# Accumulating into the padded output tensor, PE warm-up matmuls, and a per-chunk lagged schedule for the expert down-projection

A Trainium2 kernel in raw Bass, reviewed for correctness before it was run.

## The reference

~~~python
import numpy as np
import jax
import jax.numpy as jnp
def _softmax(x, axis=-1):
    return jax.nn.softmax(x, axis=axis)
def _gelu(x):
    return jax.nn.gelu(x, approximate=True)
def _silu(x):
    return jax.nn.silu(x)
def _sigmoid(x):
    return jax.nn.sigmoid(x)
def _layernorm(x, axis=-1, eps=1e-05):
    m = jnp.mean(x, axis=axis, keepdims=True)
    v = jnp.var(x, axis=axis, keepdims=True)
    return (x - m) / jnp.sqrt(v + eps)
def _scatter_add(tgt, idx, src, axis=0):
    return tgt.at[idx].add(src)
def _segment_sum(src, seg, n):
    return jax.ops.segment_sum(src, seg, n)
kernel_name = 'mk_decoder_preln_d1_seqx_r8_36881b'
def setup_inputs(seed: int=0):
    np.random.seed(seed)
    _w = jnp.asarray
    def _rec_inputs():
        import jax
        import jax.numpy as jnp
        _rk = jax.random.key(seed)
        x = 0.0002417 + 0.9998 * jax.random.normal(jax.random.fold_in(_rk, 1), (8, 128, 128), jnp.float32)
        _lenS = 128 - jax.random.randint(jax.random.fold_in(_rk, 7), (8,), 0, max(1, 128 // 4) + 1, jnp.int32)
        _lenS2 = 77 - jax.random.randint(jax.random.fold_in(_rk, 8), (8,), 0, max(1, 77 // 4) + 1, jnp.int32)
        _ctx_1024P = jax.random.normal(jax.random.fold_in(_rk, 11), (8, 16, 128), jnp.float32)
        _ctx_1024c = jax.random.dirichlet(jax.random.fold_in(_rk, 511), 0.3 * jnp.ones((16,), jnp.float32), (8, 77))
        _ctx_1024t = jnp.einsum('bsk,bkd->bsd', _ctx_1024c, _ctx_1024P)
        _ctx_1024t = _ctx_1024t * jax.lax.rsqrt(jnp.mean(jnp.square(_ctx_1024t)) + 1e-12) * 0.953939
        ctx_1024 = 7.22013e-05 + 1.00017 * (_ctx_1024t + 0.3 * jax.random.normal(jax.random.fold_in(_rk, 611), (8, 77, 128), jnp.float32))
        return (x, ctx_1024)
    x, ctx_1024 = _rec_inputs()
    def _L0_attn_setup():
        import math
        import jax, jax.numpy as jnp
        import numpy as np
        B, C, D = (4, 256, 128)
        DQ = DV = 64
        H = 16
        key = jax.random.key(seed)
        kx, kq, kk, kv, kw = jax.random.split(key, 5)
        x = jax.random.normal(kx, (B, C, D), dtype=jnp.float32)
        Q = jax.random.normal(kq, (DQ, D, H), dtype=jnp.float32) / math.sqrt(D)
        K = jax.random.normal(kk, (DQ, D, H), dtype=jnp.float32) / math.sqrt(D)
        V = jax.random.normal(kv, (DV, D, H), dtype=jnp.float32) / math.sqrt(D)
        W = jax.random.normal(kw, (D, DV, H), dtype=jnp.float32) / math.sqrt(DV)
        return {'x': x, 'Q': Q, 'K': K, 'V': V, 'W': W}
    _L0_attn_all = _L0_attn_setup()
    _L0_attn_in = {k: v for k, v in _L0_attn_all.items() if k in ('Q', 'K', 'V', 'W')}
    del _L0_attn_all
    def _L0_xattn_setup():
        import jax, jax.numpy as jnp
        import numpy as np
        D_MODEL = 128
        B, S = (4, 256)
        key = jax.random.key(seed)
        ks = jax.random.split(key, 10)
        s = 1.0 / np.sqrt(D_MODEL)
        return {'k': jax.random.normal(ks[0], (B, S, D_MODEL), jnp.float32), 'v': jax.random.normal(ks[1], (B, S, D_MODEL), jnp.float32), 'q': jax.random.normal(ks[2], (B, S, D_MODEL), jnp.float32), 'Wk': jax.random.normal(ks[3], (D_MODEL, D_MODEL), jnp.float32) * s, 'Wv': jax.random.normal(ks[4], (D_MODEL, D_MODEL), jnp.float32) * s, 'bv': jnp.zeros((D_MODEL,), jnp.float32), 'Wq': jax.random.normal(ks[5], (D_MODEL, D_MODEL), jnp.float32) * s, 'bq': jnp.zeros((D_MODEL,), jnp.float32), 'Wo': jax.random.normal(ks[6], (D_MODEL, D_MODEL), jnp.float32) * s, 'bo': jnp.zeros((D_MODEL,), jnp.float32)}
    _L0_xattn_all = _L0_xattn_setup()
    _L0_xattn_in = {k: v for k, v in _L0_xattn_all.items() if k in ('Wk', 'Wv', 'bv', 'Wq', 'bq', 'Wo', 'bo')}
    del _L0_xattn_all
    def _L0_ffn_setup():
        import jax, jax.numpy as jnp
        import numpy as np
        TOP_K = 2
        CAPACITY_FACTOR = 1.25
        def _moe_forward(x, gate_w, wi_gate, wi_up, wo):
            B, S, D = x.shape
            E = wi_gate.shape[0]
            N = B * S
            capacity = max(int(N / E * CAPACITY_FACTOR), 1)
            x_flat = x.reshape(N, D)
            router_logits = x_flat @ gate_w.T
            router_probs = jax.nn.softmax(router_logits, axis=-1)
            top_k_probs, top_k_idx = jax.lax.top_k(router_probs, TOP_K)
            top_k_probs = top_k_probs / jnp.sum(top_k_probs, axis=-1, keepdims=True)
            out = jnp.zeros_like(x_flat)
            experts = jnp.arange(E, dtype=jnp.int32)
            for k in range(TOP_K):
                eid = top_k_idx[:, k]
                ew = top_k_probs[:, k]
                onehot = (eid[:, None] == experts[None, :]).astype(jnp.int32)
                pos_all = jnp.cumsum(onehot, axis=0) - 1
                pos = jnp.take_along_axis(pos_all, eid[:, None].astype(jnp.int32), axis=1)[:, 0]
                valid = pos < capacity
                pos_c = jnp.where(valid, pos, 0)
                disp = jnp.zeros((E, capacity, D), x_flat.dtype).at[eid, pos_c].add(jnp.where(valid[:, None], x_flat, 0.0))
                gate = jax.nn.silu(jnp.einsum('ecd,efd->ecf', disp, wi_gate))
                up = jnp.einsum('ecd,efd->ecf', disp, wi_up)
                expert_out = jnp.einsum('ecf,edf->ecd', gate * up, wo)
                tok_out = expert_out[eid, pos_c]
                out = out + jnp.where(valid[:, None], ew[:, None] * tok_out, 0.0)
            return out.reshape(B, S, D)
        key = jax.random.key(seed)
        k1, k2, k3, k4, k5 = jax.random.split(key, 5)
        B, S, D, F, E = (4, 256, 128, 512, 8)
        return {'x': jax.random.normal(k1, (B, S, D), dtype=jnp.float32), 'gate_w': jax.random.normal(k2, (E, D), dtype=jnp.float32) * 0.02, 'wi_gate': jax.random.normal(k3, (E, F, D), dtype=jnp.float32) * 0.02, 'wi_up': jax.random.normal(k4, (E, F, D), dtype=jnp.float32) * 0.02, 'wo': jax.random.normal(k5, (E, D, F), dtype=jnp.float32) * 0.02}
    _L0_ffn_all = _L0_ffn_setup()
    _L0_ffn_in = {k: v for k, v in _L0_ffn_all.items() if k in ('gate_w', 'wi_gate', 'wi_up', 'wo')}
    del _L0_ffn_all
    return {'x': x, 'ctx_1024': ctx_1024, 'L0_attn_Q': _L0_attn_in['Q'], 'L0_attn_K': _L0_attn_in['K'], 'L0_attn_V': _L0_attn_in['V'], 'L0_attn_W': _L0_attn_in['W'], 'L0_xattn_Wk': _L0_xattn_in['Wk'], 'L0_xattn_Wv': _L0_xattn_in['Wv'], 'L0_xattn_bv': _L0_xattn_in['bv'], 'L0_xattn_Wq': _L0_xattn_in['Wq'], 'L0_xattn_bq': _L0_xattn_in['bq'], 'L0_xattn_Wo': _L0_xattn_in['Wo'], 'L0_xattn_bo': _L0_xattn_in['bo'], 'L0_ffn_gate_w': _L0_ffn_in['gate_w'], 'L0_ffn_wi_gate': _L0_ffn_in['wi_gate'], 'L0_ffn_wi_up': _L0_ffn_in['wi_up'], 'L0_ffn_wo': _L0_ffn_in['wo']}
def reference(x, ctx_1024, L0_attn_Q, L0_attn_K, L0_attn_V, L0_attn_W, L0_xattn_Wk, L0_xattn_Wv, L0_xattn_bv, L0_xattn_Wq, L0_xattn_bq, L0_xattn_Wo, L0_xattn_bo, L0_ffn_gate_w, L0_ffn_wi_gate, L0_ffn_wi_up, L0_ffn_wo):
    import jax
    import jax.numpy as jnp
    def _L0_attn_ref(x, Q, K, V, W):
        import math
        import jax, jax.numpy as jnp
        import numpy as np
        B, C, D = (4, 256, 128)
        DQ = DV = 64
        H = 16
        d_query, d_embed, num_heads = Q.shape
        d_value = V.shape[0]
        sq = math.sqrt(d_query / d_embed)
        sv = math.sqrt(d_value / d_embed)
        q = jnp.einsum('qdh,bcd->bhcq', Q, x) * sq
        k = jnp.einsum('qdh,bcd->bhcq', K, x) * sq
        v = jnp.einsum('vdh,bcd->bhcv', V, x) * sv
        att = jnp.einsum('bhcq,bhCq->bhcC', q, k) / d_query
        T = x.shape[1]
        causal = jnp.arange(T)[:, None] >= jnp.arange(T)[None, :]
        att = jnp.where(causal, att, -jnp.inf)
        p = jax.nn.softmax(att, axis=-1)
        y = jnp.einsum('bhcC,bhCv->bhcv', p, v)
        z = jnp.einsum('dvh,bhcv->bcd', W, y) * (math.sqrt(d_embed / d_value) / num_heads)
        return z
    def _L0_xattn_ref(k, v, q, Wk, Wv, bv, Wq, bq, Wo, bo):
        import jax, jax.numpy as jnp
        import numpy as np
        D_MODEL = 128
        B, S = (4, 256)
        kp = jnp.einsum('bsd,ed->bse', k, Wk)
        vp = jnp.einsum('bsd,ed->bse', v, Wv) + bv
        qp = jnp.einsum('bsd,ed->bse', q, Wq) + bq
        scale = 1.0 / jnp.sqrt(jnp.float32(kp.shape[-1]))
        scores = jnp.einsum('bqd,bkd->bqk', qp, kp) * scale
        probs = jax.nn.softmax(scores, axis=-1)
        ctx = jnp.einsum('bqk,bkd->bqd', probs, vp)
        return jnp.einsum('bqd,ed->bqe', ctx, Wo) + bo
    def _L0_ffn_ref(x, gate_w, wi_gate, wi_up, wo):
        import jax, jax.numpy as jnp
        import numpy as np
        TOP_K = 2
        CAPACITY_FACTOR = 1.25
        def _moe_forward(x, gate_w, wi_gate, wi_up, wo):
            B, S, D = x.shape
            E = wi_gate.shape[0]
            N = B * S
            capacity = max(int(N / E * CAPACITY_FACTOR), 1)
            x_flat = x.reshape(N, D)
            router_logits = x_flat @ gate_w.T
            router_probs = jax.nn.softmax(router_logits, axis=-1)
            top_k_probs, top_k_idx = jax.lax.top_k(router_probs, TOP_K)
            top_k_probs = top_k_probs / jnp.sum(top_k_probs, axis=-1, keepdims=True)
            out = jnp.zeros_like(x_flat)
            experts = jnp.arange(E, dtype=jnp.int32)
            for k in range(TOP_K):
                eid = top_k_idx[:, k]
                ew = top_k_probs[:, k]
                onehot = (eid[:, None] == experts[None, :]).astype(jnp.int32)
                pos_all = jnp.cumsum(onehot, axis=0) - 1
                pos = jnp.take_along_axis(pos_all, eid[:, None].astype(jnp.int32), axis=1)[:, 0]
                valid = pos < capacity
                pos_c = jnp.where(valid, pos, 0)
                disp = jnp.zeros((E, capacity, D), x_flat.dtype).at[eid, pos_c].add(jnp.where(valid[:, None], x_flat, 0.0))
                gate = jax.nn.silu(jnp.einsum('ecd,efd->ecf', disp, wi_gate))
                up = jnp.einsum('ecd,efd->ecf', disp, wi_up)
                expert_out = jnp.einsum('ecf,edf->ecd', gate * up, wo)
                tok_out = expert_out[eid, pos_c]
                out = out + jnp.where(valid[:, None], ew[:, None] * tok_out, 0.0)
            return out.reshape(B, S, D)
        return _moe_forward(x, gate_w, wi_gate, wi_up, wo)
    x = x + _L0_attn_ref(_layernorm(x, axis=-1), L0_attn_Q, L0_attn_K, L0_attn_V, L0_attn_W)
    x = x + _L0_xattn_ref(ctx_1024, ctx_1024, _layernorm(x, axis=-1), L0_xattn_Wk, L0_xattn_Wv, L0_xattn_bv, L0_xattn_Wq, L0_xattn_bq, L0_xattn_Wo, L0_xattn_bo)
    x = x + _L0_ffn_ref(_layernorm(x, axis=-1), L0_ffn_gate_w, L0_ffn_wi_gate, L0_ffn_wi_up, L0_ffn_wo)
    return x
_drawn_inputs = setup_inputs
def setup_inputs(seed=0):
    import zlib
    import numpy as np
    out = dict(_drawn_inputs(seed))
    spreads = {'L0_xattn_bv': (0.0, 0.1), 'L0_xattn_bq': (0.0, 0.332), 'L0_xattn_bo': (0.0, 0.1)}
    factors = {'L0_attn_Q': 8.0,
     'L0_attn_K': 8.0,
     'L0_ffn_gate_w': 8.0,
     'L0_ffn_wi_gate': 8.0,
     'L0_ffn_wi_up': 8.0,
     'L0_ffn_wo': 8.0}
    for name, (base, spread) in spreads.items():
        noise = np.random.default_rng([zlib.crc32(name.encode()), seed]).standard_normal(out[name].shape)
        drawn = base * np.exp(spread * noise) if base else spread * noise
        out[name] = jnp.asarray(drawn.astype(out[name].dtype))
    for name, factor in factors.items():
        out[name] = (out[name] * factor).astype(out[name].dtype)
    return out
~~~

## The kernel before

This version passed the check below.

Parts that the change does not touch are left out, as marked.

~~~python
from contextlib import ExitStack
import concourse.bass as bass
from concourse import mybir
F32 = mybir.dt.float32
F32R = mybir.dt.float32r
BF16 = mybir.dt.bfloat16
I32 = mybir.dt.int32
U32 = mybir.dt.uint32
ALU = mybir.AluOpType
ACT = mybir.ActivationFunctionType
AX_X = mybir.AxisListType.X
def decoder_layer(nc, x, ctxT, q_w, k_w, v_w, w_w, wkT, wvT, bv, wq, bq, woT, bo, gate_wT,
                  wgT, wuT, wdT, out):
    B, T, D = x.shape
    H = 2 * q_w.shape[1]
    DQ = q_w.shape[0] // 2
    DV = v_w.shape[1] // H
    S2 = ctxT.shape[1] // B
    E, F = wgT.shape[1:]
    N = B * T
    CAP = max(int(N / E * 1.25), 1)
    NT = 3
    TILE = 2 * -(-CAP // NT)
    SLOTS = NT * TILE
    P = 128
    assert T == P and D == P and 2 * DV == P and 2 * DQ == P
    GH = 4
    NG = H // GH
    G = B * NG
    NP = H // 2
    FC = F // P
    assert TILE <= P
    ROW = D + 2
    EPS = 1e-5
    BIG = 1e30
    A_SCALE = -(DQ / D) / DQ
    Z_SCALE = (DV / D) ** 0.5 * (D / DV) ** 0.5 / H
    X_SCALE = -float(D) ** -0.5
    HALF = B * S2 // 2
    NV = 2
    VC = H * DV // NV
    TH = 2
    NJ = H // TH
    NTP = B // 2 * NJ
    TR = NJ + 2
    WR = 4
    LEAD = NG + 2
    disp = nc.dram_tensor("dispatched_rows", [E * SLOTS + 2 * B * P, ROW], F32).ap()
    acc = nc.dram_tensor("accumulated_out", [N + NT * P, D], F32).ap()
    with ExitStack() as ctx:
        def sb(name, shape, dt=F32):
            return ctx.enter_context(nc.sbuf_tensor(name, shape, dt))
        def sem(name):
            return ctx.enter_context(nc.semaphore(name))
        x2 = sb("x2", [P, B, D])
        bv_sb = sb("bv_sb", [P, 1])
        bq_sb = sb("bq_sb", [P, 1])
        gw_sb = sb("gw_sb", [P, E])
        gw_centred = sb("gw_centred", [P, E])
        w_raw = sb("w_raw", [P, 2, 3, F])
        w_hi = sb("w_hi", [P, WR, 3, F], F32R)
        w_lo = sb("w_lo", [P, WR, 3, F], F32R)
        ident = sb("ident", [P, P])
        before = sb("before", [P, P], BF16)
        ones_b = sb("ones_b", [P, P], BF16)
        iota_e = sb("iota_e", [P, 2, E])
        dump_row = sb("dump_row", [P, B, 2])
        base_row = sb("base_row", [P, B, 2])
        minus_half = sb("minus_half", [P, B])
        blank = sb("blank", [P, NT, ROW])
        stat1 = sb("stat1", [P, B, 6])
        mv1 = sb("mv1", [P, B, 2])
# ... lines 73 to 98 left out
        with ExitStack() as attention_phase:
            def sb1(name, shape, dt=F32):
                return attention_phase.enter_context(nc.sbuf_tensor(name, shape, dt))
            with ExitStack() as weight_phase:
                def sb0(name, shape, dt=F32):
                    return weight_phase.enter_context(nc.sbuf_tensor(name, shape, dt))
# ... lines 105 to 143 left out
            pT_sb = sb1("pT_sb", [P, 2, GH, T])
        dsp = sb("dsp", [P, E, NT, ROW])
        dT_hi = sb("dT_hi", [P, 2, SLOTS], F32R)
        dT_lo = sb("dT_lo", [P, 2, SLOTS], F32R)
        sg = sb("sg", [P, 2, SLOTS])
        hT = sb("hT", [P, 2, SLOTS])
        hT_hi = sb("hT_hi", [P, 2, FC, SLOTS], F32R)
        hT_lo = sb("hT_lo", [P, 2, FC, SLOTS], F32R)
        oT = sb("oT", [P, SLOTS])
        eo = sb("eo", [P, 2, NT, D])
        ps = ctx.enter_context(nc.psum_tensor("ps", [P, 8, 512], F32))
        PROJ, SC, PT, YB, MB = [0, 1], [2, 3], 4, 5, [6, 7]
        A_BANK = [PT, YB] + MB
        GATE, UP, DT, OT, OUT_B = [0, 1], [2, 3], 4, 5, [6, 7]
        names = """vw_in ctx_in small_in gate_in consts_ok blank_ok blank_out
        mv1_ok rstd1_ok xn_ok xnT_ok xnT_lo_ok A_ps A_hi_ok A_ok vw_hi_ok vw_lo_ok
        proj_ps proj_ok s_ps min_ok exp_ok sinv_ok pn_ok pt_ps pt_ok y_ps y_ok
        bq_ok wq_ok gw_ps gw_ok diff_ok pre_ps pre_ok vo_ps vo_ok za_ps z_ps x1_ok mv2_ok mv3_ok rstd2_ok rstd3_ok s2_ok x1T_ps
        x1T_ok s2_ps s2min_ok s2inv_ok p2_ok p2T_ps p2T_ok o2_ps x2_ok xn3_ok x2T_ps x2T_ok lg_ps
        top_ok ratio_ok wts_ok oh_ok pf_ps taken_ok slot_ok acc_out dve_step pool_step scattered
        w_hi_ok w_lo_ok dT_ps dT_hi_ok dT_ok g_ps u_ps sg_ok h_ok h_hi_ok h_lo_ok oT_ps oT_ok o_ps eo_ok
        added final""".split()
        S = {n: sem(n) for n in names}
        qk_in = [sem(f"qk_in{i}") for i in range(2)]
        x_in = [sem(f"x_in{i}") for i in range(B // 2)]
        w_in = [sem(f"w_in{i}") for i in range(2)]
        rows_in = [sem(f"rows_in{e}") for e in range(E)]
        PLACE = dict(za=0, z=2, stat2=3, rstd2=4, tr2=4, x1T=5, sc2=6, min2=7, p2=8, trp2=9,
                     p2T=10, o2=12, stat3=12, rstd3=13, tr3=13, x2T=14, lg=16, choice=16, xn3=17,
                     ratio=18, pf=18, weights=19, slots=20, scatter=21)
        ORDER = dict(pe=["proj", "c0", "scores", "c1", "trp", "c2", "att", "c3"],
                     act=["proj", "c0", "c1", "exps", "c2", "y", "c3"],
                     dve=["c0", "c1", "min", "inv", "pt", "c2", "c3", "hi"],
                     pool=["c0", "norm", "c1", "lo", "c2", "c3"])
        V_LEAD = 1
        PRE_FIRST = 4
        PREP = dict(stats=-8, rstd=-7, norm=-5, low=-1)
        STEPS = range(-1, G + 3 + max(PLACE.values()) // 4)
        def chain_at(n, place, steps):
            at = 4 * n + place
            found = []
            for b in range(B):
                for k in steps:
                    if 4 * (NG * b + NG + 2) + PLACE[k] == at:
                        found.append((b, k))
            return found
        def projections(n):
            uses = []
            if n < NJ - LEAD:
                uses += [("t", t) for t in (2 * n + 4, 2 * n + 5)]
            elif n + LEAD < NTP:
                uses.append(("t", n + LEAD))
            b, k = divmod(n + V_LEAD, NG)
            if 0 <= b < B and k < NV:
                uses.append(("v", b, k))
            i, k = divmod(n + LEAD + 2, 2 * NG)
            if 1 <= i < B // 2 and k == 0:
                uses.append(("x", i))
            return uses
        def prepared(n, place, step):
            i, at = divmod(4 * (n + LEAD + 1) + place, 8 * NG)
            at -= 8 * NG if at > 4 * NG else 0
            i += 1 if at < 0 else 0
            return i if 1 <= i < B // 2 and at == PREP[step] else None
        USES = [("x", 0), ("t", 0), ("t", 1)] + [u for n in STEPS for u in projections(n)]
        TURN = {u: i for i, u in enumerate(USES)}
        PRE = {PRE_FIRST + i: i for i in range(11)}
        CHUNKS = 3 * WR
        FIRST_CHUNK = 3
        block = ctx.enter_context(nc.Block())
        @block.sync
        def _(sp):
            def load_x(i):
                sp.dma_start(x_sb[:, 2 * i:2 * i + 2, :], x[2 * i:2 * i + 2].rearrange("b t d -> t b d")) \
                    .then_inc(x_in[i], 16)
            load_x(0)
            for i in range(2):
                half = slice(i * NP // 2, (i + 1) * NP // 2)
                sp.dma_start(kw_sb[:, half, :], k_w[:, half, :]).then_inc(qk_in[i], 16)
            sp.dma_start(vw_sb[:, :], v_w).then_inc(S["vw_in"], 16)
            load_x(1)
            sp.dma_start(ctxT_sb[:, :], ctxT).then_inc(S["ctx_in"], 16)
            for dst, src in ((wkT_sb, wkT), (wvT_sb, wvT), (wq_sb, wq), (woT_sb, woT),
                             (bv_sb, bv.rearrange("(p a) -> p a", a=1)),
                             (bq_sb, bq.rearrange("(p a) -> p a", a=1)),
                             (bo_bc, bo.rearrange("(a d) -> a d", a=1).to_broadcast([S2, D]))):
                sp.dma_start(dst[:, :], src).then_inc(S["small_in"], 16)
            sp.dma_start(ww_sb[:, :, :], w_w).then_inc(S["gate_in"], 16)
            sp.dma_start(gw_sb[:, :], gate_wT).then_inc(S["gate_in"], 16)
            load_x(2)
            load_x(3)
            def load_expert(e):
                if e >= 2:
                    sp.wait_ge(S["w_hi_ok"], 3 * (e - 1))
                    sp.wait_ge(S["w_lo_ok"], 3 * (e - 1))
                sp.dma_start(w_raw[:, e % 2, 0, :], wgT[:, e, :]).then_inc(w_in[e % 2], 16)
                sp.dma_start(w_raw[:, e % 2, 1, :], wuT[:, e, :]).then_inc(w_in[e % 2], 16)
                sp.dma_start(w_raw[:, e % 2, 2, :], wdT[:, e, :, :].rearrange("p f d -> p (f d)")) \
                    .then_inc(w_in[e % 2], 16)
            load_expert(0)
            load_expert(1)
            sp.wait_ge(S["blank_ok"], 2)
            rows_of = disp[0:E * SLOTS, :].rearrange("(e s) r -> s e r", e=E)
            for i in range(NT):
                sp.dma_start(rows_of[i * TILE:(i + 1) * TILE],
                             blank[0:TILE, i, :].unsqueeze(1).to_broadcast([TILE, E, ROW])) \
                    .then_inc(S["blank_out"], 16)
            sp.dma_start(acc[N:N + NT * P, :].rearrange("(t p) d -> p t d", p=P), blank[:, :, 0:D]) \
                .then_inc(S["blank_out"], 16)
            for b in range(B):
                if b + 2 < WR + 2:
                    load_expert(b + 2)
                sp.wait_ge(S["x2_ok"], b + 1)
                sp.dma_start(acc[b * T:(b + 1) * T, :], x2[:, b, :]).then_inc(S["acc_out"], 16)
            sp.wait_ge(S["scattered"], 2 * B * 16)
            for e in range(E):
                sp.dma_start(dsp[0:TILE, e, :, :],
                             disp[e * SLOTS:(e + 1) * SLOTS, :].rearrange("(p t) r -> p t r", t=NT)) \
                    .then_inc(rows_in[e], 16)
            for e in range(WR + 2, E):
                load_expert(e)
            sp.wait_ge(S["added"], 16 * NT * E)
            sp.dma_start(out.rearrange("b t d -> (b t) d"), acc[0:N, :]).then_inc(S["final"], 16)
            sp.wait_ge(S["final"], 16)
        @block.gpsimd
        def _(pool):
            g = nc.gpsimd
            n_link = [0]
            def link(ins):
                n_link[0] += 1
                ins.then_inc(S["pool_step"], 1)
                pool.wait_ge(S["pool_step"], n_link[0])
            g.memset(minus_half[:, :], -0.5)
            link(g.memset(ident[:, :], 0.0))
            g.affine_select(out=ident[:, :], in_=ident[:, :], compare_op=ALU.not_equal, fill=1.0,
                            base=0, pattern=[[-1, P]], channel_multiplier=1)
            link(g.memset(causal[:, :], 0.0))
            g.affine_select(out=causal[:, :], in_=causal[:, :], compare_op=ALU.is_ge, fill=BIG,
                            base=0, pattern=[[-1, P]], channel_multiplier=1).then_inc(S["consts_ok"], 1)
            def rstd_1(i):
                pool.wait_ge(S["mv1_ok"], i + 1)
                two = rstd1[:, 2 * i:2 * i + 2]
                link(g.tensor_scalar(two, mv1[:, 2 * i:2 * i + 2, 1], EPS, None, ALU.add))
                g.tensor_tensor(two, two, minus_half[:, 0:2], ALU.pow).then_inc(S["rstd1_ok"], 1)
            rstd_1(0)
            g.tensor_scalar(centre[:, :], ident[:, :], -1.0 / D, None, ALU.add).then_inc(S["consts_ok"], 1)
            for i in range(NV):
                pool.wait_ge(S["vw_hi_ok"], i + 1)
                cols = slice(i * VC, (i + 1) * VC)
                g.tensor_tensor(vw_lo[:, cols], vw_sb[:, cols], vw_hi[:, cols].bitcast(F32), ALU.subtract) \
                    .then_inc(S["vw_lo_ok"], 1)
            link(g.memset(before[:, :], 1.0))
# ... lines 296 to 298 left out
            g.iota(iota_e[:, :, :], pattern=[[0, 2], [1, E]], base=0, channel_multiplier=0,
                   allow_small_or_imprecise_dtypes=True)
            g.iota(dump_row[:, :, :], pattern=[[2 * P, B], [P, 2]], base=E * SLOTS, channel_multiplier=1,
                   allow_small_or_imprecise_dtypes=True)
            g.iota(base_row[:, :, :], pattern=[[-2 * P, B], [CAP - P, 2]], base=-E * SLOTS,
                   channel_multiplier=-1, allow_small_or_imprecise_dtypes=True)
            g.memset(taken[:, :, :], 0.0)
            g.iota(rows[:, :, :, D + 1].bitcast(I32), pattern=[[T, B], [0, 2]], base=0,
                   channel_multiplier=1)
            g.memset(blank[:, :, 0:D + 1], 0.0).then_inc(S["blank_ok"], 1)
            g.iota(blank[:, :, D + 1].bitcast(I32), pattern=[[P, NT]], base=N,
                   channel_multiplier=1).then_inc(S["blank_ok"], 1)
            def split_lo(i):
                e, k = divmod(i, 3)
                pool.wait_ge(S["w_hi_ok"], i + 1)
                g.tensor_tensor(w_lo[:, e % WR, k, :], w_raw[:, e % 2, k, :], w_hi[:, e % WR, k, :].bitcast(F32),
                                ALU.subtract).then_inc(S["w_lo_ok"], 1)
            def rstd_of(k, b):
                pool.wait_ge(S[f"mv{2 + k}_ok"], b + 1)
                if k and b:
                    pool.wait_ge(S["ratio_ok"], b)
                one = rstd[:, k:k + 1]
                link(g.tensor_scalar(one, mv[:, k, 1:2], EPS, None, ALU.add))
                g.tensor_tensor(one, one, minus_half[:, 0:1], ALU.pow).then_inc(S[f"rstd{2 + k}_ok"], 1)
            def chain(n, place):
# ... lines 324 to 326 left out
                for b, k in chain_at(n, place, ("rstd2", "rstd3", "scatter")):
# ... lines 328 to 331 left out
                    else:
# ... lines 333 to 335 left out
                        for c in range(2):
                            pool.indirect_dma_start(
                                out=disp, out_offset=bass.IndirectOffsetOnAxis(ap=slot[:, b, c:c + 1], axis=0),
                                in_=rows[:, b, c, :], in_offset=None).then_inc(S["scattered"], 16)
            for n in STEPS:
                for it in ORDER["pool"]:
                    if it == "norm" and 0 <= n < G:
                        pool.wait_ge(S["sinv_ok"], n + 1)
                        if n >= 2:
                            pool.wait_ge(S["pt_ps"], n - 1)
                        g.tensor_tensor(pn_sb[:, n % 2, :, :], p_sb[:, n % 3, :, :],
                                        sinv[:, n % 4, :].unsqueeze(2).to_broadcast([P, GH, T]), ALU.mult) \
                            .then_inc(S["pn_ok"], 1)
                    elif it == "lo" and 0 <= n - FIRST_CHUNK < CHUNKS:
                        split_lo(n - FIRST_CHUNK)
                    elif it[0] == "c":
                        chain(n, int(it[1]))
            pool.wait_ge(S["acc_out"], 16 * B)
            for e in range(E):
                if 1 <= e <= E - WR:
                    for k in range(3):
                        split_lo(3 * (e - 1 + WR) + k)
                pool.wait_ge(S["eo_ok"], NT * (e + 1))
                if e:
                    pool.wait_ge(S["added"], 16 * NT * e)
                for i in range(NT):
                    pool.indirect_dma_start(
                        out=acc, out_offset=bass.IndirectOffsetOnAxis(
                            ap=dsp[0:TILE, e, i, D + 1:D + 2].bitcast(I32), axis=0),
                        in_=eo[0:TILE, e % 2, i, :], in_offset=None, compute_op=ALU.add) \
                        .then_inc(S["added"], 16)
        @block.scalar
        def _(act):
            a = nc.scalar
            for i in range(2):
                half = slice(i * NP // 2, (i + 1) * NP // 2)
                act.dma_start(qw_sb[:, half, :], q_w[:, half, :]).then_inc(qk_in[i], 16)
            def high_A(i):
                act.wait_ge(S["A_ps"], 2 * (i // 2 + 1))
                a.activation(A_hi[:, GH * i:GH * i + GH, :], ps[:, A_BANK[i], :], ACT.Copy,
                             scale=A_SCALE).then_inc(S["A_hi_ok"], 1)
            def copy_projection(u):
                act.wait_ge(S["proj_ps"], TURN[u] + 1)
                src = ps[:, PROJ[TURN[u] % 2], :]
                if u[0] == "x":
                    a.copy(xnT_hi[:, 2 * u[1]:2 * u[1] + 2, :], src[:, 0:2 * T]).then_inc(S["proj_ok"], 1)
                    return
                if u[0] == "t":
                    if u[1] >= TR:
                        p, j = divmod(u[1] - TR, NJ)
                        act.wait_ge(S["s_ps"], NG * (2 * p + 1) + TH * j // GH + 1)
                    dst = tT_sb[:, u[1] % TR, :, :, :]
# ... lines 388 to 393 left out
            def copy_y(i):
                b, k = divmod(i, 2)
                act.wait_ge(S["y_ps"], 2 * i + 2)
                if b >= 2:
                    act.wait_ge(S["z_ps"], b - 1)
                a.copy(yT_sb[:, b % 2, 4 * k:4 * k + 4, :], ps[:, YB, :]).then_inc(S["y_ok"], 1)
            def exps(n):
# ... lines 401 to 405 left out
                for h in range(GH):
                    last = a.activation(p_sb[:, n % 3, h, :], s_sb[:, n % 2, h, :], ACT.Exp,
                                        bias=smin[:, n % 4, h:h + 1], scale=-1.0,
                                        accum_out=ssum[:, n % 4, h:h + 1])
                last.then_inc(S["exp_ok"], 1)
            def chain(n, place):
                for b, k in chain_at(n, place, ("x1T", "p2", "p2T", "x2T", "ratio")):
# ... lines 413 to 452 left out
            def dispatch_hi(e):
                act.wait_ge(S["dT_ps"], e + 1)
                if e >= 2:
                    act.wait_ge(S["u_ps"], FC * (e - 1))
                a.copy(dT_hi[:, e % 2, :], ps[:, DT, 0:SLOTS]).then_inc(S["dT_hi_ok"], 1)
            def out_of(e):
                act.wait_ge(S["oT_ps"], e + 1)
                if e:
                    act.wait_ge(S["o_ps"], e)
                a.copy(oT[:, :], ps[:, OT, 0:SLOTS]).then_inc(S["oT_ok"], 1)
            def weigh(e):
                act.wait_ge(S["o_ps"], e + 1)
                if e >= 2:
                    act.wait_ge(S["added"], 16 * NT * (e - 1))
                for i in range(NT):
                    a.activation(eo[0:TILE, e % 2, i, :], ps[0:TILE, OUT_B[e % 2], i * D:(i + 1) * D],
                                 ACT.Copy, scale=dsp[0:TILE, e, i, D:D + 1]).then_inc(S["eo_ok"], 1)
            dispatch_hi(0)
            for e in range(E):
                for f in range(FC):
# ... lines 473 to 481 left out
                    if e >= 2:
                        act.wait_ge(S["oT_ps"], e - 1)
                    a.copy(hT_hi[:, e % 2, f, :], hT[:, i % 2, :]).then_inc(S["h_hi_ok"], 1)
                    if f == 2 and e:
                        out_of(e - 1)
# ... lines 487 to 491 left out
        def _(dve):
# ... lines 493 to 498 left out
            def layer_norm_1(i):
# ... lines 500 to 503 left out
                for b in (2 * i, 2 * i + 1):
                    last = v.bn_aggr(mv1[:, b, :], stat1[:, b, :])
                last.then_inc(S["mv1_ok"], 1)
            def normed_1(i):
                dve.wait_ge(S["rstd1_ok"], i + 1)
                dve.wait_ge(S["mv1_ok"], i + 1)
                for b in (2 * i, 2 * i + 1):
                    last = v.tensor_scalar(xn[:, b, :], x_sb[:, b, :], mv1[:, b, 0:1], rstd1[:, b:b + 1],
                                           ALU.subtract, ALU.mult)
                last.then_inc(S["xn_ok"], 1)
            def transposed_1(i):
                dve.wait_ge(S["proj_ok"], TURN["x", i] + 1)
# ... lines 516 to 533 left out
            def row_min(n):
# ... lines 535 to 537 left out
                for h in range(GH):
                    last = v.tensor_tensor_reduce(out=s_sb[:, n % 2, h, :], in0=ps[:, SC[n % 2], h * T:(h + 1) * T],
                                                  in1=causal[:, :], scale=1.0, scalar=3e38,
                                                  op0=ALU.add, op1=ALU.min, accum_out=smin[:, n % 4, h:h + 1])
                last.then_inc(S["min_ok"], 1)
            def inverse(n):
                dve.wait_ge(S["exp_ok"], n + 1)
# ... lines 545 to 547 left out
            def copy_pt(n):
                dve.wait_ge(S["pt_ps"], n + 1)
                if n >= 2:
                    dve.wait_ge(S["y_ps"], n - 1)
                v.tensor_copy(pT_sb[:, n % 2, :, :], ps[:, PT, :]).then_inc(S["pt_ok"], 1)
            def pre_copy(i):
                dve.wait_ge(S["pre_ps"], i + 1)
# ... lines 555 to 652 left out
            def split_hi(i):
                e, k = divmod(i, 3)
                dve.wait_ge(w_in[e % 2], 48 * (e // 2 + 1))
                if e >= WR:
                    dve.wait_ge(S["oT_ps"], e - WR + 1)
                v.tensor_copy(w_hi[:, e % WR, k, :], w_raw[:, e % 2, k, :]).then_inc(S["w_hi_ok"], 1)
            def context(n, place):
                i = PRE.get(4 * n + place, -1)
# ... lines 661 to 691 left out
            def hidden_lo(i):
                e, f = divmod(i, FC)
                dve.wait_ge(S["h_hi_ok"], i + 1)
                v.tensor_tensor(hT_lo[:, e % 2, f, :], hT[:, i % 2, :], hT_hi[:, e % 2, f, :].bitcast(F32),
                                ALU.subtract).then_inc(S["h_lo_ok"], 1)
            dispatch_lo(0)
            for i in range(E * FC):
# ... lines 699 to 701 left out
                if i >= 2:
                    dve.wait_ge(S["h_lo_ok"], i - 1)
                v.tensor_tensor(hT[:, i % 2, :], ps[:, UP[i % 2], 0:SLOTS], sg[:, i % 2, :], ALU.mult) \
                    .then_inc(S["h_ok"], 1)
# ... lines 706 to 714 left out
        def _(pe):
            mm = nc.tensor.matmul
            def fold(c):
                pe.wait_ge(qk_in[c], 32)
                for j in range(GH):
                    for r in range(2):
# ... lines 721 to 723 left out
                        if j == GH - 1:
                            ins.then_inc(S["A_ps"], 1)
            def split_mm(out_ap, w_hi_ap, w_lo_ap, m_hi_ap, m_lo_ap, start=True, stop=True):
                mm(out_ap, w_hi_ap, m_lo_ap, start=start, stop=False)
                mm(out_ap, w_hi_ap, m_hi_ap, start=False, stop=False)
                return mm(out_ap, w_lo_ap, m_hi_ap, start=False, stop=stop)
            def project(u):
# ... lines 731 to 736 left out
                if u[0] == "x":
                    pe.wait_ge(S["consts_ok"], 1)
                    pe.wait_ge(S["xn_ok"], u[1] + 1)
                    for j in range(2):
                        last = nc.tensor.transpose(bank[:, j * T:(j + 1) * T], xn[:, 2 * u[1] + j, :],
                                                   ident[:, :])
                    last.then_inc(S["proj_ps"], 1)
                    return
                if u[0] == "t":
# ... lines 746 to 753 left out
                else:
# ... lines 755 to 757 left out
                    last = split_mm(bank, xnT_hi[:, b, :], xnT_lo[:, b, :], vw_hi[:, cols], vw_lo[:, cols])
                last.then_inc(S["proj_ps"], 1)
            def scores(n):
                b, g = divmod(n, NG)
# ... lines 762 to 765 left out
                for j in range(GH):
                    t = NJ * (b // 2) + (GH * g + j) // TH
                    last = mm(ps[:, SC[n % 2], j * T:(j + 1) * T], tT_sb[:, t % TR, j % TH, b % 2, :],
                              xnT[:, b, :], start=True, stop=True)
                last.then_inc(S["s_ps"], 1)
            def transpose_p(n):
                pe.wait_ge(S["pn_ok"], n + 1)
                if n:
                    pe.wait_ge(S["pt_ok"], n)
                else:
                    pe.wait_ge(S["A_ok"], A_BANK.index(PT) + 1)
                for j in range(GH):
                    last = nc.tensor.transpose(ps[:, PT, j * T:(j + 1) * T], pn_sb[:, n % 2, j, :],
                                               ident[:, :])
                last.then_inc(S["pt_ps"], 1)
            def attend(n):
                b, g = divmod(n, NG)
# ... lines 783 to 788 left out
                for j in range(GH):
                    col = ((n % 2) * 2 + j // 2) * T
                    r = (j % 2) * DV
                    last = mm(ps[r:r + DV, YB, col:col + T], v_sb[:, b % 2, GH * g + j, :],
                              pT_sb[:, n % 2, j, :], start=True, stop=True)
                last.then_inc(S["y_ps"], 1)
            def context(n, place):
                i = PRE.get(4 * n + place, -1)
                k, h = divmod(i, 2)
                if 0 <= i < 8:
# ... lines 799 to 809 left out
                    w, src = ((wkT_sb, ctxT_sb), (wvT_sb, ctxT_sb), (wq_sb, kpT), (bq_bc, kpT))[k]
                    mm(ps[:, MB[h], 0:HALF], w[:, :], src[:, h * HALF:(h + 1) * HALF],
                       start=True, stop=True).then_inc(S["pre_ps"], 1)
                elif 8 <= i < 10:
                    pe.wait_ge(S["pre_ok"], i - 1)
                    for j in range(4):
                        b = 4 * h + j
                        last = mm(ps[0:S2, MB[h], j * D:(j + 1) * D], vpT[:, b * S2:(b + 1) * S2], woT_sb[:, :],
                                  start=True, stop=True)
                    last.then_inc(S["vo_ps"], 1)
                elif i == 10:
                    pe.wait_ge(S["vo_ok"], 1)
                    pe.wait_ge(S["gate_in"], 32)
                    pe.wait_ge(S["consts_ok"], 2)
                    mm(ps[:, MB[0], 0:E], centre[:, :], gw_sb[:, :], start=True, stop=True) \
                        .then_inc(S["gw_ps"], 1)
            def chain(n, place):
                for b, k in chain_at(n, place, ("za", "z", "tr2", "sc2", "trp2", "o2", "tr3", "lg", "pf")):
                    chain_step(b, k)
            def chain_step(b, k):
                m = MB[b % 2]
                if k in ("za", "z"):
# ... lines 832 to 838 left out
                    for p in range(0 if first else NP // 2, NP // 2 if first else NP):
                        last = mm(ps[:, m, 0:D], yT_sb[:, b % 2, p, :], ww_sb[:, p, :],
                                  start=(p == 0), stop=(p == NP - 1))
                    last.then_inc(S["za_ps" if first else "z_ps"], 1)
                elif k == "tr2":
                    pe.wait_ge(S["x1_ok"], b + 1)
                    nc.tensor.transpose(ps[:, m, 0:T], x1[:, b % 2, :], ident[:, :]).then_inc(S["x1T_ps"], 1)
                elif k == "sc2":
                    pe.wait_ge(S["x1T_ok"], b + 1)
                    mm(ps[:, m, 0:S2], x1T[:, :], qk2[:, b * S2:(b + 1) * S2],
                       start=True, stop=True).then_inc(S["s2_ps"], 1)
                elif k == "trp2":
                    pe.wait_ge(S["p2_ok"], b + 1)
                    nc.tensor.transpose(ps[0:S2, m, 0:T], p2[:, :], ident[:, :]).then_inc(S["p2T_ps"], 1)
                elif k == "o2":
                    pe.wait_ge(S["p2T_ok"], b + 1)
                    mm(ps[:, m, 0:D], p2T[:, :], vo[:, b, :], start=True, stop=True).then_inc(S["o2_ps"], 1)
                elif k == "tr3":
                    pe.wait_ge(S["x2_ok"], b + 1)
                    nc.tensor.transpose(ps[:, m, 0:T], x2[:, b, :], ident[:, :]).then_inc(S["x2T_ps"], 1)
                elif k == "lg":
                    pe.wait_ge(S["x2T_ok"], b + 1)
                    mm(ps[:, m, 0:E], x2T[:, :], gw_centred[:, :], start=True, stop=True) \
                        .then_inc(S["lg_ps"], 1)
                elif k == "pf":
                    pe.wait_ge(S["oh_ok"], b + 1)
                    if b:
                        pe.wait_ge(S["taken_ok"], b)
                    mm(ps[:, m, 0:2 * E], before[:, :], oh[:, :, :].rearrange("p k e -> p (k e)"),
                       start=True, stop=False)
                    mm(ps[:, m, 0:2 * E], ones_b[:, :], taken[:, :, :].rearrange("p k e -> p (k e)"),
                       start=False, stop=True).then_inc(S["pf_ps"], 1)
            project(("x", 0))
            fold(0)
            fold(1)
            project(("t", 0))
            project(("t", 1))
            for n in STEPS:
                for it in ORDER["pe"]:
                    if it == "proj":
                        for u in projections(n):
                            project(u)
                    elif it == "scores" and 0 <= n + 1 < G:
                        scores(n + 1)
                    elif it == "trp" and 0 <= n - 1 < G:
                        transpose_p(n - 1)
                    elif it == "att" and 0 <= n - 2 < G:
                        attend(n - 2)
                    elif it[0] == "c":
                        chain(n, int(it[1]))
                        context(n, int(it[1]))
            def dispatch(e):
                pe.wait_ge(rows_in[e], 16)
                if e:
                    pe.wait_ge(S["dT_ok"], e)
                for i in range(NT):
                    last = nc.tensor.transpose(ps[:, DT, i * TILE:(i + 1) * TILE], dsp[0:TILE, e, i, 0:D],
                                               ident[0:TILE, 0:TILE])
                last.then_inc(S["dT_ps"], 1)
            def down(e):
                if e:
                    pe.wait_ge(S["oT_ok"], e)
                for f in range(FC):
                    pe.wait_ge(S["h_lo_ok"], FC * e + f + 1)
                    cols = slice(f * D, (f + 1) * D)
                    last = split_mm(ps[:, OT, 0:SLOTS], w_hi[:, e % WR, 2, cols], w_lo[:, e % WR, 2, cols],
                                    hT_hi[:, e % 2, f, :], hT_lo[:, e % 2, f, :],
                                    start=(f == 0), stop=(f == FC - 1))
                last.then_inc(S["oT_ps"], 1)
            def by_row(e):
                pe.wait_ge(S["oT_ok"], e + 1)
                if e >= 2:
                    pe.wait_ge(S["eo_ok"], NT * (e - 1))
                for i in range(NT):
                    last = nc.tensor.transpose(ps[0:TILE, OUT_B[e % 2], i * D:(i + 1) * D],
                                               oT[:, i * TILE:(i + 1) * TILE],
                                               ident[:, :])
                last.then_inc(S["o_ps"], 1)
            dispatch(0)
            for e in range(E):
                pe.wait_ge(S["dT_ok"], e + 1)
                pe.wait_ge(S["w_lo_ok"], 3 * (e + 1))
                for f in range(FC):
                    i = e * FC + f
                    if i >= 2:
                        pe.wait_ge(S["h_ok"], i - 1)
                    cols = slice(f * P, (f + 1) * P)
                    split_mm(ps[:, GATE[i % 2], 0:SLOTS], w_hi[:, e % WR, 0, cols], w_lo[:, e % WR, 0, cols],
                             dT_hi[:, e % 2, :], dT_lo[:, e % 2, :]).then_inc(S["g_ps"], 1)
                    split_mm(ps[:, UP[i % 2], 0:SLOTS], w_hi[:, e % WR, 1, cols], w_lo[:, e % WR, 1, cols],
                             dT_hi[:, e % 2, :], dT_lo[:, e % 2, :]).then_inc(S["u_ps"], 1)
                    if f == 0 and e + 1 < E:
                        dispatch(e + 1)
                    if f == 2 and e:
                        down(e - 1)
                    if f == 3 and e:
                        by_row(e - 1)
            down(E - 1)
            by_row(E - 1)
def kernel(**inputs):
    import numpy as _np
    import concourse.bacc as _bacc
    from concourse import mybir as _mybir
    from concourse.bass_utils import run_bass_kernel_spmd as _run
    i = {k: _np.asarray(v) for k, v in inputs.items()}
    B, T, D = i["x"].shape
    DQ, _, H = i["L0_attn_Q"].shape
    DV = i["L0_attn_V"].shape[0]
    E, F, _ = i["L0_ffn_wi_gate"].shape
    def halves(w):
        return w.reshape(DQ, D, H // 8, 2, 4).transpose(3, 0, 2, 4, 1).reshape(2 * DQ, H // 2, D)
    arrays = {
        "x": i["x"],
        "ctxT": i["ctx_1024"].reshape(-1, D).T,
        "q_w": halves(i["L0_attn_Q"]),
        "k_w": halves(i["L0_attn_K"]),
        "v_w": i["L0_attn_V"].transpose(1, 2, 0).reshape(D, H * DV),
        "w_w": i["L0_attn_W"].reshape(D, DV, H // 2, 2).transpose(3, 1, 2, 0).reshape(2 * DV, H // 2, D),
        "wkT": i["L0_xattn_Wk"].T,
        "wvT": i["L0_xattn_Wv"].T,
        "bv": i["L0_xattn_bv"],
        "wq": i["L0_xattn_Wq"],
        "bq": i["L0_xattn_bq"],
        "woT": i["L0_xattn_Wo"].T,
        "bo": i["L0_xattn_bo"],
        "gate_wT": i["L0_ffn_gate_w"].T,
        "wgT": i["L0_ffn_wi_gate"].transpose(2, 0, 1),
        "wuT": i["L0_ffn_wi_up"].transpose(2, 0, 1),
        "wdT": i["L0_ffn_wo"].reshape(E, D, F // 128, 128).transpose(3, 0, 2, 1),
    }
    arrays = {k: _np.ascontiguousarray(v) for k, v in arrays.items()}
    nc = _bacc.Bacc("TRN2", target_bir_lowering=False, num_devices=1)
    args = [nc.dram_tensor(k, v.shape, _mybir.dt.from_np(v.dtype), kind="ExternalInput").ap()
            for k, v in arrays.items()]
    out = nc.dram_tensor("out", (B, T, D), _mybir.dt.float32, kind="ExternalOutput").ap()
    decoder_layer(nc, *args, out)
    r = _run(nc, [arrays], core_ids=[0])
    return r.results[0]["out"]
~~~

## The change

The change drops the DRAM accumulator and its final copy. The residual rows, the blank scratch rows and the expert scatter-adds go straight into `out`, which gains 384 scratch rows that the host slices off. Dummy matmuls before the first projection and before the expert phase keep the PE clock warm. The down-projection is issued one chunk at a time, three chunks behind gate and up, so that PE no longer waits on a whole expert's hidden state at once.

~~~diff
--- before.py
+++ after.py
@@ -8,8 +8,9 @@
 U32 = mybir.dt.uint32
 ALU = mybir.AluOpType
 ACT = mybir.ActivationFunctionType
 AX_X = mybir.AxisListType.X
+SCRATCH_ROWS = 3 * 128
 def decoder_layer(nc, x, ctxT, q_w, k_w, v_w, w_w, wkT, wvT, bv, wq, bq, woT, bo, gate_wT,
                   wgT, wuT, wdT, out):
     B, T, D = x.shape
     H = 2 * q_w.shape[1]
@@ -28,9 +29,9 @@
     NG = H // GH
     G = B * NG
     NP = H // 2
     FC = F // P
-    assert TILE <= P
+    assert TILE <= P and NT * P == SCRATCH_ROWS
     ROW = D + 2
     EPS = 1e-5
     BIG = 1e30
     A_SCALE = -(DQ / D) / DQ
@@ -45,9 +46,8 @@
     TR = NJ + 2
     WR = 4
     LEAD = NG + 2
     disp = nc.dram_tensor("dispatched_rows", [E * SLOTS + 2 * B * P, ROW], F32).ap()
-    acc = nc.dram_tensor("accumulated_out", [N + NT * P, D], F32).ap()
     with ExitStack() as ctx:
         def sb(name, shape, dt=F32):
             return ctx.enter_context(nc.sbuf_tensor(name, shape, dt))
         def sem(name):
@@ -161,9 +161,9 @@
         bq_ok wq_ok gw_ps gw_ok diff_ok pre_ps pre_ok vo_ps vo_ok za_ps z_ps x1_ok mv2_ok mv3_ok rstd2_ok rstd3_ok s2_ok x1T_ps
         x1T_ok s2_ps s2min_ok s2inv_ok p2_ok p2T_ps p2T_ok o2_ps x2_ok xn3_ok x2T_ps x2T_ok lg_ps
         top_ok ratio_ok wts_ok oh_ok pf_ps taken_ok slot_ok acc_out dve_step pool_step scattered
         w_hi_ok w_lo_ok dT_ps dT_hi_ok dT_ok g_ps u_ps sg_ok h_ok h_hi_ok h_lo_ok oT_ps oT_ok o_ps eo_ok
-        added final""".split()
+        added""".split()
         S = {n: sem(n) for n in names}
         qk_in = [sem(f"qk_in{i}") for i in range(2)]
         x_in = [sem(f"x_in{i}") for i in range(B // 2)]
         w_in = [sem(f"w_in{i}") for i in range(2)]
@@ -177,8 +177,10 @@
                      pool=["c0", "norm", "c1", "lo", "c2", "c3"])
         V_LEAD = 1
         PRE_FIRST = 4
         PREP = dict(stats=-8, rstd=-7, norm=-5, low=-1)
+        WARM = (8, 20)
+        DOWN_LAG = 3
         STEPS = range(-1, G + 3 + max(PLACE.values()) // 4)
         def chain_at(n, place, steps):
             at = 4 * n + place
             found = []
@@ -247,25 +249,23 @@
             for i in range(NT):
                 sp.dma_start(rows_of[i * TILE:(i + 1) * TILE],
                              blank[0:TILE, i, :].unsqueeze(1).to_broadcast([TILE, E, ROW])) \
                     .then_inc(S["blank_out"], 16)
-            sp.dma_start(acc[N:N + NT * P, :].rearrange("(t p) d -> p t d", p=P), blank[:, :, 0:D]) \
+            sp.dma_start(out[N:N + NT * P, :].rearrange("(t p) d -> p t d", p=P), blank[:, :, 0:D]) \
                 .then_inc(S["blank_out"], 16)
             for b in range(B):
                 if b + 2 < WR + 2:
                     load_expert(b + 2)
                 sp.wait_ge(S["x2_ok"], b + 1)
-                sp.dma_start(acc[b * T:(b + 1) * T, :], x2[:, b, :]).then_inc(S["acc_out"], 16)
+                sp.dma_start(out[b * T:(b + 1) * T, :], x2[:, b, :]).then_inc(S["acc_out"], 16)
             sp.wait_ge(S["scattered"], 2 * B * 16)
             for e in range(E):
                 sp.dma_start(dsp[0:TILE, e, :, :],
                              disp[e * SLOTS:(e + 1) * SLOTS, :].rearrange("(p t) r -> p t r", t=NT)) \
                     .then_inc(rows_in[e], 16)
             for e in range(WR + 2, E):
                 load_expert(e)
             sp.wait_ge(S["added"], 16 * NT * E)
-            sp.dma_start(out.rearrange("b t d -> (b t) d"), acc[0:N, :]).then_inc(S["final"], 16)
-            sp.wait_ge(S["final"], 16)
         @block.gpsimd
         def _(pool):
             g = nc.gpsimd
             n_link = [0]
@@ -359,9 +359,9 @@
                 if e:
                     pool.wait_ge(S["added"], 16 * NT * e)
                 for i in range(NT):
                     pool.indirect_dma_start(
-                        out=acc, out_offset=bass.IndirectOffsetOnAxis(
+                        out=out, out_offset=bass.IndirectOffsetOnAxis(
                             ap=dsp[0:TILE, e, i, D + 1:D + 2].bitcast(I32), axis=0),
                         in_=eo[0:TILE, e % 2, i, :], in_offset=None, compute_op=ALU.add) \
                         .then_inc(S["added"], 16)
         @block.scalar
@@ -867,8 +867,11 @@
                     mm(ps[:, m, 0:2 * E], before[:, :], oh[:, :, :].rearrange("p k e -> p (k e)"),
                        start=True, stop=False)
                     mm(ps[:, m, 0:2 * E], ones_b[:, :], taken[:, :, :].rearrange("p k e -> p (k e)"),
                        start=False, stop=True).then_inc(S["pf_ps"], 1)
+            pe.wait_ge(S["consts_ok"], 1)
+            for i in range(WARM[0]):
+                mm(ps[:, SC[0], 0:P], ident[:, :], ident[:, :], start=True, stop=True)
             project(("x", 0))
             fold(0)
             fold(1)
             project(("t", 0))
@@ -894,18 +897,19 @@
                 for i in range(NT):
                     last = nc.tensor.transpose(ps[:, DT, i * TILE:(i + 1) * TILE], dsp[0:TILE, e, i, 0:D],
                                                ident[0:TILE, 0:TILE])
                 last.then_inc(S["dT_ps"], 1)
-            def down(e):
-                if e:
+            def down(i):
+                e, f = divmod(i, FC)
+                pe.wait_ge(S["h_lo_ok"], i + 1)
+                if f == 0 and e:
                     pe.wait_ge(S["oT_ok"], e)
-                for f in range(FC):
-                    pe.wait_ge(S["h_lo_ok"], FC * e + f + 1)
-                    cols = slice(f * D, (f + 1) * D)
-                    last = split_mm(ps[:, OT, 0:SLOTS], w_hi[:, e % WR, 2, cols], w_lo[:, e % WR, 2, cols],
-                                    hT_hi[:, e % 2, f, :], hT_lo[:, e % 2, f, :],
-                                    start=(f == 0), stop=(f == FC - 1))
-                last.then_inc(S["oT_ps"], 1)
+                cols = slice(f * D, (f + 1) * D)
+                last = split_mm(ps[:, OT, 0:SLOTS], w_hi[:, e % WR, 2, cols], w_lo[:, e % WR, 2, cols],
+                                hT_hi[:, e % 2, f, :], hT_lo[:, e % 2, f, :],
+                                start=(f == 0), stop=(f == FC - 1))
+                if f == FC - 1:
+                    last.then_inc(S["oT_ps"], 1)
             def by_row(e):
                 pe.wait_ge(S["oT_ok"], e + 1)
                 if e >= 2:
                     pe.wait_ge(S["eo_ok"], NT * (e - 1))
@@ -913,8 +917,11 @@
                     last = nc.tensor.transpose(ps[0:TILE, OUT_B[e % 2], i * D:(i + 1) * D],
                                                oT[:, i * TILE:(i + 1) * TILE],
                                                ident[:, :])
                 last.then_inc(S["o_ps"], 1)
+            pe.wait_ge(S["w_hi_ok"], 3)
+            for i in range(WARM[1]):
+                mm(ps[:, PT, :], w_hi[:, 0, 0, 0:P], w_hi[:, 0, 0, :], start=True, stop=True)
             dispatch(0)
             for e in range(E):
                 pe.wait_ge(S["dT_ok"], e + 1)
                 pe.wait_ge(S["w_lo_ok"], 3 * (e + 1))
@@ -928,13 +935,14 @@
                     split_mm(ps[:, UP[i % 2], 0:SLOTS], w_hi[:, e % WR, 1, cols], w_lo[:, e % WR, 1, cols],
                              dT_hi[:, e % 2, :], dT_lo[:, e % 2, :]).then_inc(S["u_ps"], 1)
                     if f == 0 and e + 1 < E:
                         dispatch(e + 1)
-                    if f == 2 and e:
-                        down(e - 1)
-                    if f == 3 and e:
+                    if i >= DOWN_LAG:
+                        down(i - DOWN_LAG)
+                    if f == FC - 1 and e:
                         by_row(e - 1)
-            down(E - 1)
+            for i in range(E * FC - DOWN_LAG, E * FC):
+                down(i)
             by_row(E - 1)
 def kernel(**inputs):
     import numpy as _np
     import concourse.bacc as _bacc
@@ -969,8 +977,8 @@
     arrays = {k: _np.ascontiguousarray(v) for k, v in arrays.items()}
     nc = _bacc.Bacc("TRN2", target_bir_lowering=False, num_devices=1)
     args = [nc.dram_tensor(k, v.shape, _mybir.dt.from_np(v.dtype), kind="ExternalInput").ap()
             for k, v in arrays.items()]
-    out = nc.dram_tensor("out", (B, T, D), _mybir.dt.float32, kind="ExternalOutput").ap()
+    out = nc.dram_tensor("out", (B * T + SCRATCH_ROWS, D), _mybir.dt.float32, kind="ExternalOutput").ap()
     decoder_layer(nc, *args, out)
     r = _run(nc, [arrays], core_ids=[0])
-    return r.results[0]["out"]
+    return r.results[0]["out"][:B * T].reshape(B, T, D)
~~~

## The check

The check is the build for the chip, then a run in the instruction-level simulator with its race detector on. The run must end, and the outputs must be finite and agree with the reference within bounds. The ways it can end:

A. it passes
B. a data race: two accesses to the same memory (SBUF, PSUM or DRAM) that nothing orders, a PSUM bank conflict among them
C. a semaphore race: a wait that different increments can meet, or an increment or clear that is not ordered with a wait and can change what the wait sees
D. deadlock or hang: instructions wait on each other for ever, whether the build finds the cycle, the simulator stops, or the run times out
E. NaN or inf turns up in an output or on the way
F. wrong values: finite, but they differ from the reference by more than the check allows
G. a read of memory that was never written or still holds another tile's data, or an access out of bounds
H. the build refuses the kernel: no space, an operand or instruction that the hardware rules do not allow, or a check of the builder such as low-precision accumulation
I. the chip stops the program with an error

## The review, before the run

Sizes: N=1024, E=8, CAP=160, TILE=108, SLOTS=324, FC=4, 32 chunks in all.

**Output as accumulator.** `out` has 1024+384 rows, and the new assert ties `NT * P` to 384. The blank DMA fills rows 1024..1407 and the eight `acc_out` DMAs fill rows 0..1023, so no accumulate reads an unwritten row. Pool still has `pool.wait_ge(S["acc_out"], 16 * B)` before the first scatter-add. The blank write keeps its semaphore and its place, so the ordering that served `acc` carries over. Experts are serialised by `pool.wait_ge(S["added"], 16 * NT * e)`. Blank slots carry ids N+128i+p, unique within an expert, with zero data and zero weight, so the scratch rows stay finite. SP's last wait is 16·3·8=384, exactly the total of increments. No shown line still uses `acc` or `final`. The host slice restores (B, T, D).

**First warm-up.** It reads `ident` after `consts_ok >= 1`. That increment is on causal's `affine_select`, issued after ident's. The old `project(("x", 0))` relied on the same in-order Pool completion. The increment precedes `rstd_1(0)`, Pool's first cross-engine wait, so nothing circular arises. The target is bank 2 (`SC[0]`), whose next user is `scores(0)` on the same PE stream. DVE reads the bank only after `s_ps`. Per the Trainium skill's TensorE page, matmuls start and complete in program order.

**Second warm-up.** It writes all 512 columns of bank 4 (`PT`, later `DT`). The last foreign reader is `copy_pt(G-1)`. `transpose_p` proves only `pt_ok >= G-1`. `attend(G-1)` reads the pT_sb that this copy fills, so it needs `pt_ok >= G`; its wait is in an elided line. `attend` comes earlier in PE order. Operand `w_hi[:, 0, 0, :]` is ready at `w_hi_ok >= 3`, reached by DVE around step 5. Slot 0 is rewritten only for expert 4, after `oT_ps >= 1`. The float32r shapes (128 by 128, 128 by 512) match the V projection. `dispatch(0)` then overwrites bank 4 from the same engine.

**Lagged down-projection.** At chunk i, PE issues `down(i - 3)`:
- f=0,1,2 issue expert e-1's chunks 1,2,3.
- f=3 issues expert e's chunk 0, then `by_row(e-1)`.
- Loop downs cover 0..28 and the tail covers 29..31, so each runs once.
- `oT_ps` still rises after the gate and up of (e, f=2), its old position, so ACT's `out_of(e-1)` and DVE's `split_hi` see the same order.

Bank 5: `down` with f=0 waits `oT_ok >= e`, so ACT has copied the previous sum before `start=True`. The group stays open while other banks are written. The skill's PSUM page limits a start flag's clearing to its own 2 KiB bank, and `za`/`z` already hold a group open this way. `down(0)` now runs inside expert 0; `h_lo_ok >= 1` follows ACT's last `copy_y` in ACT order, so YB is free.

Buffers: `h_lo_ok >= i+1` implies `h_hi_ok >= i+1` through `hidden_lo`. Rewriting `hT_hi`/`hT_lo` for expert e waits `oT_ps >= e-1`, after expert e-2's last chunk. Weight slots are guarded by the same semaphore.

Deadlock: at chunk i the new wait needs `hidden_lo(i-3)`. The gate matmul already waited `h_ok >= i-1`, so DVE has finished h(i-2). DVE's own `h_lo_ok >= i-1` wait before h(i) means `hidden_lo(i-3)` cannot sit behind h(i-1). The wait at f=2 (`h_lo_ok >= 4e`) equals the old one. At f=3 the `oT_ok >= e` wait is the one `by_row(e-1)` already made there.

**Numerics.** Products and their order within each OT group are unchanged.

The least trusted place is the second warm-up's write to bank 4, because its ordering rests on an elided wait in `attend`; the data dependence there requires that wait.

A 92%, B 3%, C 1%, D 2%, E 0.5%, F 0.5%, G 0.3%, H 0.5%, I 0.2%.
Forecast: A.

## The result

The version passed the check.

## Which parts matter

Each of these was run through the same check:

- the change without its part at lines 871 to 907 (from `project(("x", 0))`) of the kernel before: deadlocked ("DeadlockException: Deadlock detected! / simulate(): machine quiescent with 11 timeline(s) still parked — deadlock: /   core 0 I-1064: parked on SemWait { wait: SyncWait { sync_type: semaphore, id: 175, ant_name: Some("g_ps"), wait_mode: sem_ge_imm, wait_value: Some(5), wait_reg: None }, receive_overhead_ns: 4 }")

## Why

**The run that decides.** The reverted lines 871 to 907 hold two pieces: the first warm-up, and the new body of `down`. That variant kept the new call `down(i - DOWN_LAG)` but ran the old `down(e)`, which takes an expert number and does all four chunks.

In PE order, chunk 3 issues its gate and up, then `down(0)`, and chunk 4's gate comes after. The old body waits there for `h_lo_ok` up to 4, which is chunk 3's own low half. The tool shows a timeline parked on `g_ps` with `wait_value: Some(5)`. Each chunk's gate gives one increment, so the fifth is chunk 4's gate, which stands behind `down(0)`. PE therefore stopped before that gate.

The waits unique to the variant in that stretch are `h_lo_ok` 2 to 4. The cycle closes if ACT or DVE takes a chunk 4 step before finishing chunk 3's split. The lines that would show this are left out. Had PE passed, `down(1)` at chunk 4 would have waited first for `oT_ok >= 1`, which ACT raises in `out_of(0)` after its chunk 6 `hT_hi` copy, and PE had not issued chunk 6 (not run).

**Why lag 3 holds.** At chunk i, `down(i - 3)` waits for `h_lo_ok >= i - 2`. DVE's `dve.wait_ge(S["h_lo_ok"], i - 1)`, shifted one trip, makes h(i-1) wait for that same value. PE's next gate waits for `h_ok >= i`, which means h(i-1) is done. So the new wait asks only for what the next gate already required. After chunk 31, which has no next gate, `by_row(6)` and the old closing `down` already needed it.

Between the two waits PE issues the down matmuls themselves, which raise `oT_ps` at f=2, where the old code also waited for `h_lo_ok >= 4e` first, and at f=3 `by_row(e - 1)`. That last step itself waits for `oT_ok >= e`. ACT raises it in `out_of(e - 1)`, after its `hT_hi` copy at f=2, so chunk 4e's high half comes earlier in ACT order.

**Accumulation group.** The start and stop flags now come from four separate calls, (f == 0) and (f == FC - 1). Bank 5 has no other matmul between them. `oT_ps` rises once per expert, at the old position. Incrementing it on every chunk would have released ACT's copy of a partial sum (not run).

**Output as accumulator.** All 1024 residual rows and 384 blank rows are written. No wait on `blank_out` is shown, so that the blank rows come before any add rests on left-out lines and on the pass with the race detector on. Pool keeps `pool.wait_ge(S["acc_out"], 16 * B)` and the per-expert `added` wait. Within one expert a token appears at most once, because the top two choices differ. Blank ids N+128i+p are distinct too. Without the scratch rows the blank ids would index past `out`. SP's last wait, 16·3·8 = 384, matches every increment.

**Warm-ups.** The first writes bank 2, whose next user is `scores(0)` on PE. The second writes bank 4 after `attend(G-1)`, whose operand comes from the last `copy_pt`. Placed before that attend, it could have overwritten the last transposes while DVE read them (not run). `w_hi_ok >= 3` covers its operand.

**Not settled.** The second warm-up and the new output were never left out on their own. The first was removed only together with the `down` body. The wait inside `attend` that frees bank 4 is left out; the clean pass supports it.

## On a chip

The pass does not show that the 8 and 20 dummy matmuls raise the PE clock: the Trainium skill's page "TensorE: Matmul & The Clock Gate" describes a free-running activity window of about 3.4 µs, so the gain needs a hardware profile. Nothing shown runs the accumulating DMAs into `out` on a chip; their safety there rests on the code's `acc_out` and `added` waits, on the blank rows being written before the adds (that wait is not shown) and on the distinct row ids within one expert.

## The review in hindsight

The forecast was right. The deciding step was the distance argument: "DVE's own `h_lo_ok >= i-1` wait before h(i) means `hidden_lo(i-3)` cannot sit behind h(i-1)". It shows that a lag of three chunks asks for nothing the pipeline had not already promised. The run with the old `down` body, which asks at chunk 3 for that chunk's own result, stopped.

The argument has one real gap. It follows DVE but not ACT, although `hidden_lo(i-3)` also needs ACT's `h_hi` copy. The visible lines close it: the next gate's `h_ok` wait already depends on that copy, and `out_of` comes after the f=2 copy in ACT order.

The review named the second warm-up's write to bank 4 as least trusted. It closed the point through the data dependence of `attend` rather than a quoted wait, and said so. The counts of `down` calls (0..28, then 29..31) and of `added` (384) are correct.

## What to carry to other kernels

When a consumer is split from one call per group into one call per chunk, compare each new wait with the producer's progress at that point in the issuing engine's order. Check whether the engine's next step already depended on the same value, and whether anything the engine issues between the new wait and that step feeds the producer.

Change the function body and its call sites together: here the old body under the new calls deadlocked. When an output replaces an internal accumulator, check that every row an add can reach is written first, and that a semaphore wait keeps adds to the same row apart.
